# A change to a kernel

A Trainium2 kernel in raw Bass. Each change is traced through the code before it is run; then its result is given, and at the end why.

## The inputs

From the reference program:

~~~python
kernel_name = 'mk_xattn_ffn_d1_seqx_r8_b8fdf1'
~~~

The reference program's inputs, by name, type and shape:

~~~text
x: float32 [64, 64, 128]
ctx_1024: float32 [64, 64, 128]
L0_xattn_Wq: float32 [128, 128]
L0_xattn_bq: float32 [128]
L0_xattn_Wkv: float32 [256, 128]
L0_xattn_bkv: float32 [256]
L0_xattn_q_gamma: float32 [8]
L0_xattn_k_gamma: float32 [8]
L0_ffn_w1: float32 [128, 512]
L0_ffn_b1: float32 [512]
L0_ffn_w2: float32 [512, 128]
L0_ffn_b2: float32 [128]
~~~

## The kernel

This version passes the check below. Parts that the changes do not touch are left out, as marked.

~~~python
from contextlib import ExitStack
import numpy as np
import concourse.bass as bass
from concourse import mybir
F32 = mybir.dt.float32
F16 = mybir.dt.float16
I32 = mybir.dt.int32
ALU = mybir.AluOpType
ACT = mybir.ActivationFunctionType
AX = mybir.AxisListType
P = 128
BATCH, SEQ, DIM = 64, 64, 128
TOKENS = BATCH * SEQ
HEADS, DH = 16, 8
FF = 512
TILES = TOKENS // P
STEPS = TILES // 2
# ... lines 18 to 23 stand in the diff
GTOK = GT * P
CH = FF // P
UNITS = 2
# ... lines 27 to 29 left out
LN_EPS = 1e-5
# ... lines 31 to 34 left out
def xattn_ffn(nc, x_d, ctx_d, wq_d, bq_d, wkv_d, bkv_d, gq_d, gk_d, w1_d, b1_d, w2_d, b2_d, out_d):
# ... lines 36 to 40 left out
    def runs(n, count):
        return not isinstance(n, int) or 0 <= n < count
    ctx = ExitStack()
    with ctx:
        def sb(name, shape, dt=F32):
            return ctx.enter_context(nc.sbuf_tensor(name, shape, dt))
# ... lines 47 to 50 left out
        ones16 = sb("ones16", [P, P], F16)
        ln_eps = sb("ln_eps", [P, 2])
# ... lines 53 to 60 left out
        wqT = sb("wqT", [P, DIM])
        wkT = sb("wkT", [P, HEADS, DH])
        wvT = sb("wvT", [P, 2, 4, 2, DH])
        bkv_rep = sb("bkv_rep", [P, 2 * DIM])
        bv_rep = sb("bv_rep", [P, 4, 2, DH])
        gq_rep = sb("gq_rep", [P, DH])
        gk_rep = sb("gk_rep", [P, DH])
        gqk = sb("gqk", [P, DH])
        w1 = sb("w1", [P, FF])
        w2 = sb("w2", [P, CH, DIM])
        B_Q, B_K, B_1, B_2, B_END = 0, DIM, 2 * DIM, 2 * DIM + FF, 3 * DIM + FF
        b_rows = sb("b_rows", [3, B_END])
        b_rest = sb("b_rest", [3, B_END])
        b_hi = sb("b_hi", [3, B_END], F16)
        b_mid = sb("b_mid", [3, B_END], F16)
        b_pick = sb("b_pick", [3, B_END])
# ... lines 77 to 88 stand in the diff
        xn = sb("xn", [P, 2, DIM])
        xcT = sb("xcT", [P, 2, 2, P])
        qk_sq = sb("qk_sq", [P, 2, 2, DIM])
        ms = sb("ms", [P, 4 * HEADS])
# ... lines 93 to 101 stand in the diff
        attn = sb("attn", [P, 2 * DIM])
        gqk_sq = sb("gqk_sq", [P, DH])
        bound_sq = sb("bound_sq", [P, 1])
        minus_max = sb("minus_max", [P, TILES * HEADS], F16)
        row_max = sb("row_max", [P, 4, KT])
        x_guard = sb("x_guard", [P, DIM])
        c_guard = sb("c_guard", [P, DIM])
        xn_guard = sb("xn_guard", [P, 1, DIM])
# ... lines 110 to 118 left out
        bank_qk = g_hi[:, 0:512]
        bank_qkT = g_hi[:, 512:1024].bitcast(F16)
        bank_o = ps("bank_o", [P, 512])
        banks_s = [ps(f"banks_s{t}", [P, 1024]) for t in range(2)]
        def bank_s(i):
# ... lines 124 to 136 stand in the diff
        def wait(eng, name, value):
            if not isinstance(value, int) or value > 0:
                eng.wait_ge(S[name], value)
        def wait_alone(eng, name, value):
            wait(eng, name, value)
            if not isinstance(value, int):
                eng.nop(nofuse=True)
# ... lines 144 to 152 left out
        def tok(step_or_group, tile, tiles_per):
            return bass.ds((step_or_group * tiles_per + tile) * P, P)
        LOOP_FROM, LOOP_TO = 2, STEPS - 4
        @block.sync
        def _(sp):
            def load_x(s):
                wait(sp, "x_loaded", s * 16)
                sp.dma_start(x_all[:, bass.ds(s * 2 * P, 2 * P)].rearrange("p (t d) -> p t d", t=2),
                             x_tok[:, bass.ds(s * 2, 2), :]).then_inc(S["x_loaded"], 16)
            def load_c(s, par):
                wait(sp, "c_loaded", s * 16)
# ... lines 164 to 170 stand in the diff
                sp.dma_start(dst, src).then_inc(S["small_loaded"], 16)
            load_c(0, 0)
# ... lines 173 to 192 left out
            with sp.Fori(0, GROUPS) as g:
                sp.wait_ge(S["y_ready"], g + 1)
                sp.dma_start(out_tok[:, bass.ds(g * GT, GT), :],
                             x_all[:, bass.ds(g * GTOK, GTOK)].rearrange("p (t d) -> p t d", t=GT)).then_inc(S["y_stored"], 16)
            sp.wait_ge(S["y_stored"], 16 * GROUPS)
        @block.gpsimd
        def _(pool):
# ... lines 200 to 202 left out
            g.affine_select(out=ident[:], in_=ident[:], compare_op=ALU.not_equal, fill=1.0, base=0,
                            pattern=[[-1, P]], channel_multiplier=1).then_inc(S["identity_ready"], 1)
# ... lines 205 to 244 stand in the diff
                if runs(s + 2, STEPS):
                    norm_x(s + 2)
                if runs(s - 2, STEPS):
# ... lines 248 to 263 stand in the diff
                    wait(pool, "blocks_set", 2 * k + half)
                    g.memset(v_blk[k][64 * half:64 * half + 64, :, :, half, DH:DH + 1].rearrange("p b q e -> p b (q e)"), 1.0).then_inc(S["blocks_set"], 1)
# ... lines 266 to 273 stand in the diff
            with pool.Fori(LOOP_FROM // 2, LOOP_TO // 2) as j:
                step(2 * j)
# ... lines 276 to 293 left out
        def _(act):
# ... lines 295 to 298 left out
            def copy_in(s):
                wait(act, "in_t", s + 1)
                wait(act, "v_proj", s)
                a.activation(xcT[:].rearrange("p a t n -> p (a t n)"), bank_in[:], ACT.Copy).then_inc(S["in_t_copied"], 1)
            def square(s):
                wait(act, "qk_proj", s + 1)
                wait(act, "ms_ready", s)
                a.activation(qk_sq[:].rearrange("p t q d -> p (t q d)"), bank_qk, ACT.Square).then_inc(S["qk_squared"], 1)
            def rms(s):
                wait(act, "ms_ready", s + 1)
                a.activation(ms_ln[:], ms[:], ACT.Ln, bias=rms_eps[:], scale=1.0 / DH).then_inc(S["ms_logged"], 1)
                wait(act, "ms_logged", s + 1)
                wait(act, "qk_normed", s)
# ... lines 312 to 344 stand in the diff
                a.activation(xcT[:, :, 0, :], bank_in[:, 0:2 * P].rearrange("p (a n) -> p a n", a=2), ACT.Copy).then_inc(S["g_in_copied"], 1)
                act.wait_ge(S["g_qk"], t + 1)
                a.activation(qk_sq[:, 0, :, :].rearrange("p q d -> p (q d)"), bank_qk[:, 0:2 * DIM], ACT.Square).then_inc(S["g_squared"], 1)
                act.wait_ge(S["g_ms"], t + 1)
                a.activation(ms_ln[:, 0:2 * HEADS], ms[:, 0:2 * HEADS], ACT.Ln, bias=rms_eps[:], scale=1.0 / DH).then_inc(S["g_logged"], 1)
                act.wait_ge(S["g_logged"], t + 1)
                a.activation(rms_inv[:, 0:2 * HEADS], ms_ln[:, 0:2 * HEADS], ACT.Exp, scale=-0.5).then_inc(S["g_rms"], 1)
# ... lines 352 to 401 left out
            def round_first(c):
                act.wait_ge(S[("h_first", "h_proj")[c]], 1)
                a.activation(hz[0][:, GTOK * c:GTOK * (c + 1)], (bank_qk, bank_in[:])[c], ACT.Identity,
                             bias=round_c[:]).then_inc(S[("hz_first", "hz_ready")[c]], 1)
            last = STEPS - 1
            step(last - 1)
            copy_parts(last)
# ... lines 409 to 416 stand in the diff
            copy_x2(1)
# ... lines 418 to 427 left out
        def _(dve):
            v = nc.vector
            for dst, value in ((rms_eps, RMS_EPS), (round_c, ROUND), (round_out, ROUND / FIX),
                               (gelu_lo, -ROUND / FIX), (gelu_hi, (SEG - ROUND) / FIX)):
                v.memset(dst[:], value).then_inc(S["setup_dve"], 1)
            v.memset(b_parts[:], 0.0).then_inc(S["b_zeroed"], 1)
# ... lines 434 to 489 stand in the diff
                wait(dve, "pv_done", s - 1)
                for half in range(2):
                    rows = slice(64 * half, 64 * half + 64)
                    v.tensor_tensor(v_blk[par][rows, :, :, half, 0:DH],
                                    bank_in[rows, 0:4 * 64].rearrange("p (b q d) -> p b q d", b=4, d=DH),
                                    bv_rep[rows, :, :, :].rearrange("p i g d -> p (i g) d").unsqueeze(1).to_broadcast([64, 4, PAIRS, DH]),
                                    ALU.add).then_inc(S["v_evac"], 1)
# ... lines 497 to 537 stand in the diff
                instruction.then_inc(S["setup_dve"], 1)
                done += 1
                if then:
                    dve.wait_ge(S["setup_dve"], done)
            def bias_parts(cols, stage, ready):
# ... lines 543 to 548 left out
                elif stage == 2:
                    setup(v.tensor_scalar(b_pick[:, cols], b_hi[:, cols], ident[0:3, 0:1], None, ALU.mult))
                    setup(v.scalar_tensor_tensor(b_pick[:, cols], b_mid[:, cols], ident[0:3, 1:2], b_pick[:, cols], ALU.mult, ALU.add))
# ... lines 552 to 558 stand in the diff
            setup(v.tensor_tensor(gqk[:], gq_rep[:], gk_rep[:], ALU.mult))
            v.tensor_scalar(gqk[:], gqk[:], float(DH) ** -0.5, None, ALU.mult).then_inc(S["gqk_ready"], 1)
# ... lines 561 to 590 stand in the diff
                                    banks_s[j][:].rearrange("p (i k n) -> p i k n", i=2, n=64)[:, :, 0:KT, :],
                                    AX.X, ALU.max).then_inc(S["g_max"], 1)
                dve.wait_ge(S["g_max"], 2 * t + 2)
# ... lines 594 to 600 stand in the diff
                v.tensor_scalar(w1[:], w1[:], FIX, None, ALU.mult).then_inc(S["ffn_ready"], 1)
                setup(v.tensor_scalar(b_rows[:, B_1:B_2], b_rows[:, B_1:B_2], FIX, None, ALU.mult))
# ... lines 603 to 679 left out
        def _(pe):
# ... lines 681 to 684 left out
            for c in range(2):
                last = t_.transpose(bank_qk[:, DIM * (c + 1):DIM * (c + 2)], wkv_raw[:, c, :], ident[:])
            last.then_inc(S["w_transposed"], 1)
            def bias(bank, b0, width, times):
                t_.matmul(bank.rearrange("p (t d) -> p t d", t=times), ones16[:],
                          b_parts[:, b0:b0 + width].unsqueeze(1).to_broadcast([P, times, width]), start=True, stop=False)
            def transpose_in(s, par):
                wait(pe, "c_loaded", (s + 1) * 16)
                wait(pe, "v_evac", 2 * s)
                for t in range(2):
                    last = t_.transpose(bank_in[:, P * (2 + t):P * (3 + t)], c_in[par][:, t, :], ident[:])
                last.then_inc(S["c_free"], 32 if isinstance(s, int) and s == 0 else 16)
                wait(pe, "xn_ready", s + 1)
                for t in range(2):
                    last = t_.transpose(bank_in[:, P * t:P * t + P], xn[:, t, :], ident[:])
                last.then_inc(S["in_t"], 1)
            def project_qk(s):
# ... lines 702 to 764 stand in the diff
            def out_back(s):
                wait(pe, "outT_copied", s + 1)
                for a in range(4):
# ... lines 768 to 793 stand in the diff
                t_.transpose(bank_in[:, 0:P], xn_guard[:, 0, :], ident[:])
                t_.transpose(bank_in[:, P:2 * P], c_guard[:], ident[:]).then_inc(S["g_in_t"], 1)
                pe.wait_ge(S["bqk_ready"], 1)
                bias(bank_qk[:, 0:2 * DIM], B_Q, 2 * DIM, 1)
                pe.wait_ge(S["g_in_copied"], t + 1)
# ... lines 799 to 807 stand in the diff
                last.then_inc(S["g_parts_t"], 1)
                pe.wait_ge(S["g_parts_copied"], t + 1)
                for i in range(4):
                    rg = slice(ROWS * i, ROWS * i + ROWS)
                    for k in range(KT):
                        for b in range(2):
                            cols = slice(64 * b, 64 * b + 64)
                            last = t_.matmul(bank_s(i)[cols, 64 * k:64 * k + 64], partsT[0][rg, 0, k, cols], partsT[0][rg, 1, k, cols],
                                             start=True, stop=True, tile_position=(ROWS * i, 64 * b))
                last.then_inc(S["g_scores"], 1)
# ... lines 818 to 824 stand in the diff
                step(2 * j, 0)
# ... lines 826 to 828 left out
            def transpose_x2(gr):
                wait(pe, "xn2_ready", GT * (gr + 1))
                wait(pe, "x2_t_copied", gr)
                for t in range(GT):
                    last = t_.transpose(bank_in[:, P * t:P * t + P], xn2_all[:, (GT * gr + t) * P:(GT * gr + t + 1) * P], ident[:])
                last.then_inc(S["x2_t"], 1)
            ones_row = ones16[:, 0:1].to_broadcast([P, GTOK])
            def hidden(gr, u):
                n = UNITS * gr + u
                wait(pe, "x2_t_copied", gr + 1)
                wait(pe, "hz_ready", n - 1)
                for c in range(CH // UNITS):
                    f0 = P * (CH // UNITS * u + c)
                    out = banks_s[u][:, GTOK * c:GTOK * (c + 1)]
                    t_.matmul(out, b_parts[:, B_1 + f0:B_1 + f0 + P], ones_row[:], start=True, stop=False)
                    last = t_.matmul(out, w1[:, f0:f0 + P], x2T[gr % 2][:], start=False, stop=True)
                last.then_inc(S["h_proj"], 1)
# ... lines 846 to 852 stand in the diff
                    bias(bank_o[:], B_2, DIM, GT)
                for t in range(GT):
                    out = bank_o[:, DIM * t:DIM * t + DIM]
                    for c in range(CH // UNITS):
                        last = t_.matmul(out, act_q[u][:, c, P * t:P * t + P], w2[:, CH // UNITS * u + c, :],
                                         start=False, stop=(u == UNITS - 1 and t == GT - 1 and c == CH // UNITS - 1))
                last.then_inc(S[("actq0_used", "ff_proj")[u]], 1)
# ... lines 860 to 882 left out
            pe.wait_ge(S["x2_t_copied"], 1)
            hidden_first(0)
            scores(last_step, 0)
            scores(last_step, 1)
            hidden_first(1)
# ... lines 888 to 894 stand in the diff
            out_back(last_step)
# ... lines 896 to 921 left out
~~~

## The check

Each version is built for the chip and then run in the instruction-level simulator with its race detector on. The run must end, and the outputs must be finite and agree with the reference within bounds. A version can fail by a data race, a semaphore race, a deadlock, NaN or inf, wrong values, a read of memory that it has not written, or a refusal by the build. The simulator fills memory that was never written with NaN and refuses most reads of bytes that still belong to an earlier tile.

## Change 1, to the kernel above

~~~diff
--- before.py
+++ after.py
@@ -18,6 +18,8 @@
 PAIRS = HEADS // 2
 ROWS = 32
 KT = HEADS * ROWS // P
+SIDE = 2 * HEADS * ROWS
+K_BASE = SIDE + ROWS
 VW = 16
 GT = 4
 GROUPS = TILES // GT
@@ -77,12 +79,12 @@
         b_parts = sb("b_parts", [P, B_END], F16)
         x_all = sb("x_all", [P, TOKENS])
         c_in = [sb(f"c_in{k}", [P, 2, DIM]) for k in range(2)]
-        stats = sb("stats", [P, 2, 6])
-        moments = sb("moments", [P, 2, 2])
+        stats = sb("stats", [P, 2, 3])
+        stats_guard = sb("stats_guard", [P, 6])
+        moments = sb("moments", [P, 1, 2])
         var_eps = sb("var_eps", [P, 2])
         rstd = sb("rstd", [P, 2])
-        stats2 = sb("stats2", [P, 2, 6])
-        moments2 = sb("moments2", [P, 2, 2])
+        stats2 = sb("stats2", [P, 2, 3])
         var_eps2 = sb("var_eps2", [P, 2])
         rstd2 = sb("rstd2", [P, 2])
         xn2_all = sb("xn2_all", [P, TOKENS])
@@ -93,9 +95,18 @@
         ms_ln = sb("ms_ln", [P, 4 * HEADS])
         rms_inv = sb("rms_inv", [P, 4 * HEADS])
         qk_hat = sb("qk_hat", [P, 2, 2, DIM])
-        parts = sb("parts", [P, 2, 2, HEADS, 4, DH], F16)
+        parts = sb("parts", [P, 2 * K_BASE + 32], F16)
+        def side(which):
+            return parts[:, K_BASE * which:K_BASE * which + SIDE].rearrange("p (t r) -> p t r", t=2)
+        def slot(which, n):
+            return parts[:, K_BASE * which:K_BASE * which + SIDE].rearrange("p (g s d) -> p g s d", s=4, d=DH)[:, :, n, :]
+        def both(offset, stride):
+            return parts[:, offset:offset + 2 * stride].rearrange("p (w r) -> p w r", w=2)[:, :, 0:SIDE].rearrange(
+                "p w (g s d) -> p w g s d", s=4, d=DH)
+        high_slots = both(0, K_BASE + DH)[:, :, :, 0:2, :]
+        low_slot = both(2 * DH, K_BASE - 2 * DH)[:, :, :, 0, :]
         partsT = [sb(f"partsT{t}", [P, 2, KT, P], F16) for t in range(2)]
-        probs = [sb(f"probs{i}", [P, 2, 2, P]) for i in range(4)]
+        probs = [sb(f"probs{t}", [P, 4, 2, P]) for t in range(2)]
         v_blk = [sb(f"v_blk{k}", [P, 4, PAIRS, 2, VW]) for k in range(2)]
         outT = sb("outT", [P, 2, 2, P])
         den_inv = sb("den_inv", [P, 2 * HEADS])
@@ -124,13 +135,13 @@
             return banks_s[i // 2][:, 512 * (i % 2):512 * (i % 2 + 1)]
         names = """wqkv_loaded small_loaded ffw_loaded identity_set identity_ready consts_set consts_ready
             b_zeroed v_zeroed parts_zeroed blocks_set w_transposed w_ready setup_dve gqk_ready bqk_ready ffn_ready
-            x_loaded c_loaded c_free ln_stats ln_moments ln_var ln_rstd xn_centred xn_ready
+            x_loaded c_loaded c_free ln_stats ln_var ln_rstd xn_centred xn_ready
             in_t in_t_copied qk_proj qk_squared ms_ready ms_logged rms_ready qk_normed q_scaled
-            hi_ready hi2_ready lo_ready parts_t parts_t_copied0 parts_t_copied1 scores_ready probs_ready v_proj v_evac
+            hi_ready shift_ready lo_ready parts_t parts_t_copied0 parts_t_copied1 scores_ready probs_ready v_proj v_evac
             pv_done outT_copied out_back den_ready attn_ready x1_ready
             bound_sq_ready g_done g_loaded g_stats g_moments g_var g_rstd g_centred g_xn g_in_t g_in_copied
             g_qk g_squared g_ms g_logged g_rms g_normed g_scaled g_high g_parts_t g_parts_copied g_scores g_max
-            ln2_stats ln2_moments ln2_var ln2_rstd xn2_ready x2_t x2_t_copied h_first hz_first h_proj hz_ready
+            ln2_stats ln2_var ln2_rstd xn2_ready x2_t x2_t_copied h_first hz_first h_proj hz_ready
             seg_ready frac_ready glo_ready ghi_ready rise_ready slope_done gelu0_done gelu1_done actq0_ready actq1_ready
             actq0_used ff_proj ffr_ready y_ready y_stored""".split()
         S = {n: ctx.enter_context(nc.semaphore(n)) for n in names}
@@ -164,7 +175,12 @@
                 wait(sp, "c_free", s * 16 if not isinstance(s, int) or s > 1 else 0)
                 sp.dma_start(c_in[par][:], c_tok[:, bass.ds(s * 2, 2), :]).then_inc(S["c_loaded"], 16)
             load_x(0)
-            for dst, src in ((b_rows[:, B_Q:B_K], bq_d.unsqueeze(0).to_broadcast([3, DIM])),
+            for gg in range(2):
+                for half in range(2):
+                    at = B_Q + 64 * gg + 32 * half
+                    sp.dma_start(b_rows[:, at:at + 32].rearrange("p (i d) -> p i d", d=DH),
+                                 bq_d[64 * gg:64 * gg + 64].rearrange("(i f d) -> f i d", f=2, d=DH)[half].unsqueeze(0).to_broadcast([3, 4, DH])).then_inc(S["small_loaded"], 16)
+            for dst, src in (
                              (bkv_rep[:], bkv_d.unsqueeze(0).to_broadcast([P, 2 * DIM])),
                              (gq_rep[:], gq_d.unsqueeze(0).to_broadcast([P, DH])),
                              (gk_rep[:], gk_d.unsqueeze(0).to_broadcast([P, DH]))):
@@ -205,40 +221,38 @@
             g.memset(ln_eps[:], LN_EPS).then_inc(S["consts_set"], 1)
             g.memset(minus_half[:], -0.5).then_inc(S["consts_set"], 1)
             pool.wait_ge(S["consts_set"], 2)
-            def layer_norm(out, x, n, sems, count):
+            def layer_norm(out, x, mean, spread, times, n, sems, count):
                 var_done, rstd_done, centred, done = (S[name] for name in sems)
-                g.tensor_tensor(var_eps[:, 0:n], moments[:, 0:n, 1], ln_eps[:, 0:n], ALU.add).then_inc(var_done, 1)
-                g.tensor_tensor(out, x.rearrange("p (t d) -> p t d", t=n),
-                                moments[:, 0:n, 0:1].to_broadcast([P, n, DIM]), ALU.subtract).then_inc(centred, 1)
+                g.tensor_scalar(var_eps[:, 0:n], spread, times, LN_EPS, ALU.mult, ALU.add).then_inc(var_done, 1)
+                g.tensor_tensor(out, x.rearrange("p (t d) -> p t d", t=n), mean.to_broadcast([P, n, DIM]), ALU.subtract).then_inc(centred, 1)
                 pool.wait_ge(var_done, count)
                 g.tensor_tensor(rstd[:, 0:n], var_eps[:, 0:n], minus_half[:, 0:n], ALU.pow).then_inc(rstd_done, 1)
                 pool.wait_ge(centred, count)
                 pool.wait_ge(rstd_done, count)
                 g.tensor_tensor(out, out, rstd[:, 0:n].unsqueeze(2).to_broadcast([P, n, DIM]), ALU.mult).then_inc(done, 1)
             def norm_x(s):
-                wait(pool, "ln_moments", 2 * s + 2)
-                wait(pool, "in_t", s)
-                layer_norm(xn[:], x_all[:, bass.ds(s * 2 * P, 2 * P)], 2, ("ln_var", "ln_rstd", "xn_centred", "xn_ready"), s + 1)
+                wait(pool, "ln_stats", s + 1)
+                wait_alone(pool, "in_t", s)
+                layer_norm(xn[:], x_all[:, bass.ds(s * 2 * P, 2 * P)], stats[:, :, 1:2], stats[:, :, 2], 1.0 / DIM, 2,
+                           ("ln_var", "ln_rstd", "xn_centred", "xn_ready"), s + 1)
             def rstd_x2(s):
-                wait(pool, "ln2_moments", 2 * s + 2)
-                wait(pool, "xn2_ready", 2 * s)
-                g.tensor_tensor(var_eps2[:], moments2[:, :, 1], ln_eps[:], ALU.add).then_inc(S["ln2_var"], 1)
+                wait(pool, "ln2_stats", s + 1)
+                wait_alone(pool, "xn2_ready", 2 * s)
+                g.tensor_scalar(var_eps2[:], stats2[:, :, 2], 1.0 / DIM, LN_EPS, ALU.mult, ALU.add).then_inc(S["ln2_var"], 1)
                 pool.wait_ge(S["ln2_var"], s + 1)
                 g.tensor_tensor(rstd2[:], var_eps2[:], minus_half[:], ALU.pow).then_inc(S["ln2_rstd"], 1)
             def scale_q(s):
                 wait(pool, "qk_normed", s + 1)
-                q = qk_hat[:, :, 0, :].rearrange("p t (h d) -> p t h d", d=DH)
-                g.tensor_tensor(q, q, gqk[:, :].unsqueeze(1).unsqueeze(1).to_broadcast([P, 2, HEADS, DH]),
+                q = qk_hat[:, 0, :, :].rearrange("p t (h d) -> p (t h) d", d=DH)
+                g.tensor_tensor(q, q, gqk[:, :].unsqueeze(1).to_broadcast([P, 2 * HEADS, DH]),
                                 ALU.mult).then_inc(S["q_scaled"], 1)
             def lows(s):
                 wait(pool, "hi_ready", s + 1)
                 wait(pool, "parts_t", 2 * s)
-                for which, slot in ((0, 1), (1, 2)):
-                    g.tensor_tensor(parts[:, :, which, :, slot, :],
-                                    qk_hat[:, :, which, :].rearrange("p t (h d) -> p t h d", d=DH),
-                                    parts[:, :, which, :, 0, :], ALU.subtract).then_inc(S["lo_ready"], 1)
+                g.tensor_tensor(low_slot, qk_hat[:].rearrange("p w t (h d) -> p w (t h) d", d=DH), high_slots[:, :, :, 0, :],
+                                ALU.subtract).then_inc(S["lo_ready"], 1)
             def residual(s):
-                wait(pool, "attn_ready", 2 * (s + 1))
+                wait(pool, "attn_ready", s + 1)
                 xs = x_all[:, bass.ds(s * 2 * P, 2 * P)]
                 g.tensor_tensor(xs, xs, attn[:], ALU.add).then_inc(S["x1_ready"], 1)
             def step(s):
@@ -248,16 +262,16 @@
                     rstd_x2(s - 2)
                 if runs(s + 1, STEPS):
                     scale_q(s + 1)
-                    lows(s + 1)
                 if runs(s - 1, STEPS):
                     residual(s - 1)
+                if runs(s + 1, STEPS):
+                    lows(s + 1)
             g.tensor_copy(ident16[:], ident[:]).then_inc(S["consts_ready"], 1)
             g.memset(ones16[:], 1.0).then_inc(S["consts_ready"], 1)
             step(-2)
-            g.memset(parts[:, :, :, :, :, :].rearrange("p t q h s d -> p (t q h s d)"), 0.0).then_inc(S["parts_zeroed"], 1)
+            g.memset(parts[:], 0.0).then_inc(S["parts_zeroed"], 1)
             pool.wait_ge(S["parts_zeroed"], 1)
-            for t in range(2):
-                g.memset(parts[:, t, 1, :, 3, 0:1].rearrange("p h e -> p (h e)"), 1.0).then_inc(S["parts_zeroed"], 1)
+            g.memset(slot(1, 3)[:, :, 0], 1.0).then_inc(S["parts_zeroed"], 1)
             pool.wait_ge(S["v_zeroed"], 2)
             for k in range(2):
                 for half in range(2):
@@ -266,8 +280,8 @@
             pool.wait_ge(S["blocks_set"], 4)
             pool.wait_ge(S["gqk_ready"], 1)
             def guard(t):
-                pool.wait_ge(S["g_moments"], t + 1)
-                layer_norm(xn_guard[:], x_guard[:], 1, ("g_var", "g_rstd", "g_centred", "g_xn"), t + 1)
+                wait_alone(pool, "g_moments", t + 1)
+                layer_norm(xn_guard[:], x_guard[:], moments[:, :, 0:1], moments[:, :, 1], 1.0, 1, ("g_var", "g_rstd", "g_centred", "g_xn"), t + 1)
             guarded(pool, guard)
             for s in range(-1, LOOP_FROM):
                 step(s)
@@ -312,33 +326,30 @@
                 a.activation(rms_inv[:], ms_ln[:], ACT.Exp, scale=-0.5).then_inc(S["rms_ready"], 1)
             def copy_parts(s):
                 wait(act, "parts_t", 2 * s + 1)
-                wait(act, "scores_ready", 4 * s)
+                wait(act, "scores_ready", 2 * s - 1)
                 a.activation(partsT[0][:].rearrange("p q k n -> p (q k n)"), bank_qkT, ACT.Copy).then_inc(S["parts_t_copied0"], 1)
             def copy_outT(s):
                 wait(act, "pv_done", s + 1)
                 wait(act, "out_back", s)
                 a.activation(outT[:].rearrange("p t g n -> p (t g n)"), bank_o[:], ACT.Copy).then_inc(S["outT_copied"], 1)
-            def exps(s, i):
-                wait(act, "scores_ready", 4 * s + i + 1)
+            def exps(s, t):
+                wait(act, "scores_ready", 2 * s + t + 1)
                 wait(act, "pv_done", s)
-                a.activation(probs[i][:].rearrange("p t g n -> p (t g n)"), bank_s(i), ACT.Exp).then_inc(S["probs_ready"], 1)
+                a.activation(probs[t][:].rearrange("p i g n -> p (i g n)"), banks_s[t][:], ACT.Exp).then_inc(S["probs_ready"], 1)
             def step(s):
                 if runs(s + 1, STEPS):
                     square(s + 1)
+                if runs(s - 1, STEPS):
+                    copy_outT(s - 1)
+                if runs(s + 1, STEPS):
+                    rms(s + 1)
                 if runs(s, STEPS):
                     copy_parts(s)
-                if runs(s + 1, STEPS):
-                    rms(s + 1)
-                if runs(s - 1, STEPS):
-                    copy_outT(s - 1)
+                if runs(s + 2, STEPS):
+                    copy_in(s + 2)
                 if runs(s, STEPS):
                     exps(s, 0)
                     exps(s, 1)
-                if runs(s + 2, STEPS):
-                    copy_in(s + 2)
-                if runs(s, STEPS):
-                    exps(s, 2)
-                    exps(s, 3)
             act.wait_ge(S["setup_dve"], 5)
             def guard(t):
                 act.wait_ge(S["g_in_t"], t + 1)
@@ -409,8 +420,8 @@
             copy_x2(0)
             copy_outT(last - 1)
             round_first(0)
-            for i in range(4):
-                exps(last, i)
+            exps(last, 0)
+            exps(last, 1)
             round_first(1)
             copy_outT(last)
             a.preload_act_table(ACT.Gelu)
@@ -434,56 +445,44 @@
             for k in range(2):
                 v.memset(v_blk[k][:, :, :, :, :].rearrange("p b q h e -> p (b q h e)"), 0.0).then_inc(S["v_zeroed"], 1)
             v.memset(minus_max[:], 0.0).then_inc(S["g_done"], 1)
+            def by_token(s):
+                return x_all[:, bass.ds(s * 2 * P, 2 * P)].rearrange("p (t d) -> p d t", t=2)
             def ln_statistics(s):
                 wait(dve, "x_loaded", (s + 1) * 16)
-                for t in range(2):
-                    v.bn_stats(stats[:, t, :], x_all[:, tok(s, t, 2)]).then_inc(S["ln_stats"], 1)
-            def ln_aggregate(s):
                 wait(dve, "xn_ready", s)
-                wait_alone(dve, "ln_stats", 2 * s + 2)
-                for t in range(2):
-                    v.bn_aggr(moments[:, t, :], stats[:, t, :]).then_inc(S["ln_moments"], 1)
+                v.bn_stats(stats[:].rearrange("p t e -> p (t e)"), by_token(s)).then_inc(S["ln_stats"], 1)
             def ln2_statistics(s):
                 wait(dve, "x1_ready", s + 1)
-                wait(dve, "ln2_moments", 2 * s)
-                for t in range(2):
-                    v.bn_stats(stats2[:, t, :], x_all[:, tok(s, t, 2)]).then_inc(S["ln2_stats"], 1)
                 wait(dve, "xn2_ready", 2 * s)
-                wait_alone(dve, "ln2_stats", 2 * s + 2)
-                for t in range(2):
-                    v.bn_aggr(moments2[:, t, :], stats2[:, t, :]).then_inc(S["ln2_moments"], 1)
+                v.bn_stats(stats2[:].rearrange("p t e -> p (t e)"), by_token(s)).then_inc(S["ln2_stats"], 1)
             def norm_x2(s):
-                wait(dve, "ln2_moments", 2 * s + 2)
                 wait(dve, "ln2_rstd", s + 1)
                 for t in range(2):
-                    v.tensor_scalar(xn2_all[:, tok(s, t, 2)], x_all[:, tok(s, t, 2)], moments2[:, t, 0:1], rstd2[:, t:t + 1],
+                    v.tensor_scalar(xn2_all[:, tok(s, t, 2)], x_all[:, tok(s, t, 2)], stats2[:, t, 1:2], rstd2[:, t:t + 1],
                                     ALU.subtract, ALU.mult).then_inc(S["xn2_ready"], 1)
             def mean_square(s):
                 wait(dve, "qk_squared", s + 1)
                 wait(dve, "ms_logged", s)
-                v.tensor_reduce(ms[:], qk_sq[:].rearrange("p t q (h d) -> p (t q h) d", d=DH), AX.X, ALU.add).then_inc(S["ms_ready"], 1)
+                v.tensor_reduce(ms[:], qk_sq[:].rearrange("p w t (h d) -> p (w t h) d", d=DH), AX.X, ALU.add).then_inc(S["ms_ready"], 1)
             def normalise(s):
                 wait(dve, "rms_ready", s + 1)
-                wait(dve, "lo_ready", 2 * s)
-                wait(dve, "hi2_ready", 3 * s)
-                v.tensor_tensor(qk_hat[:].rearrange("p t q (h d) -> p (t q h) d", d=DH),
+                wait(dve, "lo_ready", s)
+                wait(dve, "hi_ready", s)
+                v.tensor_tensor(qk_hat[:].rearrange("p w t (h d) -> p (w t h) d", d=DH),
                                 bank_qk.rearrange("p (e d) -> p e d", d=DH),
                                 rms_inv[:].unsqueeze(2).to_broadcast([P, 4 * HEADS, DH]), ALU.mult).then_inc(S["qk_normed"], 1)
             def highs(s):
                 if isinstance(s, int) and s == 0:
-                    dve.wait_ge(S["parts_zeroed"], 3)
+                    dve.wait_ge(S["parts_zeroed"], 2)
                 wait(dve, "q_scaled", s + 1)
                 wait(dve, "parts_t", 2 * s)
-                hat = qk_hat[:].rearrange("p t q (h d) -> p (t q) h d", d=DH)
-                v.tensor_copy(parts[:, :, :, :, 0, :].rearrange("p t q h d -> p (t q) h d"), hat).then_inc(S["hi_ready"], 1)
-                v.tensor_copy(parts[:, :, 0, :, 3, 0].rearrange("p t (k i) -> p t k i", i=4),
-                              minus_max[:, bass.ds(s * 2 * HEADS, 2 * HEADS)].rearrange("p (t i k) -> p t k i", t=2, i=4)).then_inc(S["hi2_ready"], 1)
-                for which, slot in ((0, 2), (1, 1)):
-                    v.tensor_copy(parts[:, :, which, :, slot, :],
-                                  qk_hat[:, :, which, :].rearrange("p t (h d) -> p t h d", d=DH)).then_inc(S["hi2_ready"], 1)
+                hat = qk_hat[:].rearrange("p w t (h d) -> p w (t h) d", d=DH)
+                v.tensor_copy(high_slots, hat.unsqueeze(3).to_broadcast([P, 2, 2 * HEADS, 2, DH])).then_inc(S["hi_ready"], 1)
+                v.tensor_copy(slot(0, 3)[:, :, 0].rearrange("p (t k i) -> p t k i", t=2, i=4),
+                              minus_max[:, bass.ds(s * 2 * HEADS, 2 * HEADS)].rearrange("p (t i k) -> p t k i", t=2, i=4)).then_inc(S["shift_ready"], 1)
             def copy_parts(s):
                 wait(dve, "parts_t", 2 * s + 2)
-                wait(dve, "scores_ready", 4 * s)
+                wait(dve, "scores_ready", 2 * s)
                 v.tensor_copy(partsT[1][:].rearrange("p q k n -> p (q k n)"), bank_qkT).then_inc(S["parts_t_copied1"], 1)
             def bias_v(s, par):
                 wait(dve, "v_proj", s + 1)
@@ -497,41 +496,39 @@
             def heads_out(s):
                 wait(dve, "out_back", s + 1)
                 wait(dve, "x1_ready", s)
-                o = bank_o[:].rearrange("p (a i h e) -> p a i h e", i=4, h=2, e=VW)
-                v.reciprocal(den_inv[:], bank_o[:].rearrange("p (c e) -> p c e", e=VW)[:, :, DH]).then_inc(S["den_ready"], 1)
+                o = bank_o[:].rearrange("p (c e) -> p c e", e=VW)
+                v.reciprocal(den_inv[:], o[:, :, DH]).then_inc(S["den_ready"], 1)
                 wait(dve, "den_ready", s + 1)
-                for half in range(2):
-                    v.tensor_tensor(attn[:].rearrange("p (a h i d) -> p a h i d", h=2, i=4, d=DH)[:, :, half],
-                                    o[:, :, :, half, 0:DH],
-                                    den_inv[:].rearrange("p (a i h) -> p a i h", i=4, h=2)[:, :, :, half].unsqueeze(3).to_broadcast([P, 4, 4, DH]),
-                                    ALU.mult).then_inc(S["attn_ready"], 1)
+                v.tensor_tensor(attn[:].rearrange("p (c d) -> p c d", d=DH), o[:, :, 0:DH],
+                                den_inv[:].unsqueeze(2).to_broadcast([P, 2 * HEADS, DH]), ALU.mult).then_inc(S["attn_ready"], 1)
             def step(s, par):
                 if runs(s + 1, STEPS):
                     mean_square(s + 1)
                 if runs(s - 2, STEPS):
                     ln2_statistics(s - 2)
                 if runs(s + 1, STEPS):
+                    bias_v(s + 1, 1 - par)
                     normalise(s + 1)
+                if runs(s - 1, STEPS):
+                    heads_out(s - 1)
                 if runs(s, STEPS):
                     copy_parts(s)
                 if runs(s + 1, STEPS):
-                    bias_v(s + 1, 1 - par)
                     highs(s + 1)
                 if runs(s - 2, STEPS):
                     norm_x2(s - 2)
-                if runs(s - 1, STEPS):
-                    heads_out(s - 1)
                 if runs(s + 3, STEPS):
                     ln_statistics(s + 3)
-                    ln_aggregate(s + 3)
             step(-3, 1)
             dve.wait_ge(S["w_transposed"], 1)
-            v.tensor_copy(wqT[:], bank_qk[:, 0:DIM]).then_inc(S["w_ready"], 1)
+            for gg in range(2):
+                v.tensor_copy(wqT[:].rearrange("p (g f i d) -> p g i f d", g=2, f=2, d=DH)[:, gg],
+                              bank_qk[:, 64 * gg:64 * gg + 64].rearrange("p (i f d) -> p i f d", f=2, d=DH)).then_inc(S["w_ready"], 1)
             for gg in range(2):
                 kvT = bank_qk[:, DIM + DIM * gg:2 * DIM + DIM * gg].rearrange("p (h d e) -> p h d e", d=DH, e=2)
-                v.tensor_copy(wkT[:, 8 * gg:8 * gg + 8, :], kvT[:, :, :, 0]).then_inc(S["w_ready"], 1)
                 for half in range(2):
-                    v.tensor_copy(wvT[:, half, :, gg, :], kvT[:, 4 * half:4 * half + 4, :, 1]).then_inc(S["w_ready"], 1)
+                    v.tensor_copy(wkT[:, 8 * gg + 4 * half:8 * gg + 4 * half + 4, :], kvT[:, half::2, :, 0]).then_inc(S["w_ready"], 1)
+                    v.tensor_copy(wvT[:, half, :, gg, :], kvT[:, half::2, :, 1]).then_inc(S["w_ready"], 1)
             done = 5
             def setup(instruction, then=True):
                 nonlocal done
@@ -552,7 +549,7 @@
                 else:
                     v.scalar_tensor_tensor(b_parts[0:3, cols], b_rest[:, cols], ident[0:3, 2:3], b_pick[:, cols],
                                            ALU.mult, ALU.add).then_inc(S[ready], 1)
-            dve.wait_ge(S["small_loaded"], 16 * 4)
+            dve.wait_ge(S["small_loaded"], 16 * 7)
             dve.wait_ge(S["identity_ready"], 1)
             dve.wait_ge(S["b_zeroed"], 1)
             kv = bkv_rep[:].rearrange("p (h d e) -> p h d e", d=DH, e=2)
@@ -561,30 +558,34 @@
             dve.wait_ge(S["gqk_ready"], 1)
             setup(v.tensor_tensor(gqk_sq[:], gqk[:], gqk[:], ALU.mult))
             v.tensor_reduce(bound_sq[:], gqk_sq[:], AX.X, ALU.max).then_inc(S["bound_sq_ready"], 1)
-            setup(v.tensor_copy(b_rows[:, B_K:B_1].rearrange("p (h d) -> p h d", d=DH), kv[0:3, :, :, 0]))
+            for gg in range(2):
+                for half in range(2):
+                    at = B_K + 64 * gg + 32 * half
+                    setup(v.tensor_copy(b_rows[:, at:at + 32].rearrange("p (i d) -> p i d", d=DH), kv[0:3, 8 * gg + half:8 * gg + 8:2, :, 0]),
+                          then=(gg == 1 and half == 1))
             for stage in range(4):
                 bias_parts(slice(B_Q, B_1), stage, "bqk_ready")
             for half in range(2):
                 rows = slice(64 * half, 64 * half + 64)
                 for gg in range(2):
-                    h0 = 8 * gg + 4 * half
-                    setup(v.tensor_copy(bv_rep[rows, :, gg, :], kv[rows, h0:h0 + 4, :, 1]), then=(half == 1 and gg == 1))
+                    setup(v.tensor_copy(bv_rep[rows, :, gg, :], kv[rows, 8 * gg + half:8 * gg + 8:2, :, 1]), then=(half == 1 and gg == 1))
             def guard(t):
                 dve.wait_ge(S["g_loaded"], 2 * 16 * t + 32)
-                v.bn_stats(stats[:, 0, :], x_guard[:]).then_inc(S["g_stats"], 1)
+                v.bn_stats(stats_guard[:], x_guard[:]).then_inc(S["g_stats"], 1)
                 wait_alone(dve, "g_stats", t + 1)
-                v.bn_aggr(moments[:, 0, :], stats[:, 0, :]).then_inc(S["g_moments"], 1)
+                v.bn_aggr(moments[:, 0, :], stats_guard[:]).then_inc(S["g_moments"], 1)
                 dve.wait_ge(S["g_squared"], t + 1)
                 v.tensor_reduce(ms[:, 0:2 * HEADS], qk_sq[:, 0, :, :].rearrange("p q (h d) -> p (q h) d", d=DH), AX.X, ALU.add).then_inc(S["g_ms"], 1)
                 dve.wait_ge(S["g_rms"], t + 1)
-                hat = qk_hat[:, 0, :, :].rearrange("p q (h d) -> p (q h) d", d=DH)
+                hat = qk_hat[:, 0, :, :].rearrange("p t (h d) -> p (t h) d", d=DH)
                 v.tensor_tensor(hat, bank_qk[:, 0:2 * DIM].rearrange("p (e d) -> p e d", d=DH),
                                 rms_inv[:, 0:2 * HEADS].unsqueeze(2).to_broadcast([P, 2 * HEADS, DH]), ALU.mult).then_inc(S["g_normed"], 1)
                 dve.wait_ge(S["g_normed"], t + 1)
                 q = hat[:, 0:HEADS, :]
                 v.tensor_tensor(q, q, gqk[:, :].unsqueeze(1).to_broadcast([P, HEADS, DH]), ALU.mult).then_inc(S["g_scaled"], 1)
                 dve.wait_ge(S["g_scaled"], t + 1)
-                v.tensor_copy(parts[:, 0, :, :, 0, :].rearrange("p q h d -> p (q h) d"), hat).then_inc(S["g_high"], 1)
+                for which in range(2):
+                    v.tensor_copy(slot(which, 1)[:, 0:HEADS, :], hat[:, HEADS * which:HEADS * which + HEADS, :]).then_inc(S["g_high"], 1)
                 dve.wait_ge(S["g_scores"], t + 1)
                 for j in range(2):
                     v.tensor_reduce(row_max[:, 2 * j:2 * j + 2, :],
@@ -594,7 +595,7 @@
                 v.tensor_scalar(minus_max[:, bass.ds(t * HEADS, HEADS)], row_max[:].rearrange("p i k -> p (i k)"),
                                 -1.0, LOWEST_SHIFT, ALU.mult, ALU.max).then_inc(S["g_done"], 1)
             dve.wait_ge(S["xn_ready"], 1)
-            dve.wait_ge(S["parts_zeroed"], 3)
+            dve.wait_ge(S["parts_zeroed"], 2)
             guarded(dve, guard)
             def ffn_weights():
                 dve.wait_ge(S["ffw_loaded"], 16 * 4)
@@ -702,63 +703,62 @@
                 if isinstance(s, int) and s == 0:
                     pe.wait_ge(S["bqk_ready"], 1)
                 wait(pe, "qk_normed", s)
-                bias(bank_qk, B_Q, 2 * DIM, 2)
+                t_.matmul(bank_qk.rearrange("p (w t d) -> p w t d", w=2, t=2), ones16[:],
+                          b_parts[:, B_Q:B_1].rearrange("p (w d) -> p w d", w=2).unsqueeze(2).to_broadcast([P, 2, 2, DIM]), start=True, stop=False)
                 wait(pe, "in_t_copied", s + 1)
                 for t in range(2):
                     for which, w in ((0, wqT[:]), (1, wkT[:].rearrange("p h d -> p (h d)"))):
-                        out = bank_qk[:, DIM * (2 * t + which):DIM * (2 * t + which + 1)]
+                        out = bank_qk[:, DIM * (2 * which + t):DIM * (2 * which + t + 1)]
                         last = t_.matmul(out, xcT[:, which, t, :], w, start=False, stop=(t == 1 and which == 1))
                 last.then_inc(S["qk_proj"], 1)
             def project_v(s):
                 wait(pe, "in_t_copied", s + 1)
-                for half in range(2):
-                    w = wvT[:, half, :, :, :].rearrange("p i g d -> p (i g d)")
-                    for b in range(4):
+                for b in range(4):
+                    for half in range(2):
+                        w = wvT[:, half, :, :, :].rearrange("p i g d -> p (i g d)")
                         last = t_.matmul(bank_in[64 * half:64 * half + 64, 64 * b:64 * b + 64],
                                          xcT[:, 1, b // 2, 64 * (b % 2):64 * (b % 2) + 64], w, start=True, stop=True)
                 last.then_inc(S["v_proj"], 1)
             def transpose_parts(s, t):
                 if t == 0:
                     wait(pe, "hi_ready", s + 1)
-                    wait(pe, "hi2_ready", 3 * s + 3)
-                    wait(pe, "lo_ready", 2 * s + 2)
+                    wait(pe, "shift_ready", s + 1)
+                    wait(pe, "lo_ready", s + 1)
                 if t == 0:
                     wait(pe, "parts_t_copied1", s)
                 else:
                     wait(pe, "parts_t_copied0", s + 1)
                 for which in range(2):
-                    rows = parts[:, t, which, :, :, :].rearrange("p h s d -> p (h s d)")
+                    rows = side(which)[:, t, :]
                     for k in range(KT):
                         c0 = (which * KT + k) * P
                         last = t_.transpose(bank_qkT[:, c0:c0 + P], rows[:, P * k:P * k + P], ident16[:])
                 last.then_inc(S["parts_t"], 1)
             def scores(s, t):
                 wait(pe, ("parts_t_copied0", "parts_t_copied1")[t], s + 1)
+                wait(pe, "probs_ready", 2 * s + t - 1)
                 for i in range(4):
-                    if t == 0:
-                        wait(pe, "probs_ready", 4 * s + i - 3)
                     rg = slice(ROWS * i, ROWS * i + ROWS)
                     for k in range(KT):
                         half, gg = k % 2, k // 2
                         for b in range(2):
-                            cols, c0 = slice(64 * b, 64 * b + 64), (2 * t + gg) * P + 64 * b
-                            last = t_.matmul(bank_s(i)[64 * half:64 * half + 64, c0:c0 + 64],
+                            cols, c0 = slice(64 * b, 64 * b + 64), (2 * i + gg) * P + 64 * b
+                            last = t_.matmul(banks_s[t][64 * half:64 * half + 64, c0:c0 + 64],
                                              partsT[t][rg, 1, k, cols], partsT[t][rg, 0, k, cols],
                                              start=True, stop=True, tile_position=(ROWS * i, 64 * half))
-                    if t == 1:
-                        last.then_inc(S["scores_ready"], 1)
+                last.then_inc(S["scores_ready"], 1)
             def times_v(s, t, par):
+                wait(pe, "probs_ready", 2 * s + t + 1)
                 if t == 0:
-                    wait(pe, "probs_ready", 4 * s + 4)
                     wait(pe, "v_evac", 2 * s + 2)
-                    wait(pe, "attn_ready", 2 * s)
+                    wait(pe, "attn_ready", s)
                 for gg in range(2):
                     for b in range(2):
                         for i in range(4):
                             c0 = (2 * t + gg) * P + 64 * b
                             last = t_.matmul(bank_o[ROWS * i:ROWS * i + ROWS, c0:c0 + 64],
                                              v_blk[par][:, 2 * t + b, 2 * i + gg, :, :].rearrange("p h e -> p (h e)"),
-                                             probs[i][:, t, gg, 64 * b:64 * b + 64],
+                                             probs[t][:, i, gg, 64 * b:64 * b + 64],
                                              start=True, stop=True, tile_position=(0, ROWS * i))
                 if t == 1:
                     last.then_inc(S["pv_done"], 1)
@@ -768,26 +768,24 @@
                     last = t_.transpose(bank_o[:, P * a:P * a + P], outT[:, a // 2, a % 2, :], ident[:])
                 last.then_inc(S["out_back"], 1)
             def step(s, par):
+                if runs(s - 1, STEPS):
+                    times_v(s - 1, 0, 1 - par)
+                    times_v(s - 1, 1, 1 - par)
+                if runs(s + 1, STEPS):
+                    project_v(s + 1)
                 if runs(s, STEPS):
                     transpose_parts(s, 0)
                 if runs(s - 1, STEPS):
-                    times_v(s - 1, 0, 1 - par)
-                if runs(s + 1, STEPS):
-                    project_v(s + 1)
+                    out_back(s - 1)
+                if runs(s + 2, STEPS):
+                    transpose_in(s + 2, par)
                 if runs(s, STEPS):
                     transpose_parts(s, 1)
-                if runs(s - 1, STEPS):
-                    times_v(s - 1, 1, 1 - par)
-                if runs(s, STEPS):
                     scores(s, 0)
                     scores(s, 1)
                 if runs(s + 2, STEPS):
-                    transpose_in(s + 2, par)
-                if runs(s - 1, STEPS):
-                    out_back(s - 1)
-                if runs(s + 2, STEPS):
                     project_qk(s + 2)
-            pe.wait_ge(S["w_ready"], 7)
+            pe.wait_ge(S["w_ready"], 10)
             pe.wait_ge(S["consts_ready"], 2)
             def guard(t):
                 pe.wait_ge(S["g_xn"], t + 1)
@@ -799,9 +797,9 @@
                 t_.matmul(bank_qk[:, 0:DIM], xcT[:, 0, 0, :], wqT[:], start=False, stop=False)
                 t_.matmul(bank_qk[:, DIM:2 * DIM], xcT[:, 1, 0, :], wkT[:].rearrange("p h d -> p (h d)"),
                           start=False, stop=True).then_inc(S["g_qk"], 1)
-                pe.wait_ge(S["g_high"], t + 1)
+                pe.wait_ge(S["g_high"], 2 * t + 2)
                 for which in range(2):
-                    rows = parts[:, 0, which, :, :, :].rearrange("p h s d -> p (h s d)")
+                    rows = side(which)[:, 0, :]
                     for k in range(KT):
                         c0 = (which * KT + k) * P
                         last = t_.transpose(bank_qkT[:, c0:c0 + P], rows[:, P * k:P * k + P], ident16[:])
@@ -818,7 +816,7 @@
             guarded(pe, guard)
             for s in range(-2, LOOP_FROM):
                 if s == 0:
-                    pe.wait_ge(S["parts_zeroed"], 3)
+                    pe.wait_ge(S["parts_zeroed"], 2)
                     pe.wait_ge(S["blocks_set"], 4)
                 step(s, s % 2)
             with pe.Fori(LOOP_FROM // 2, LOOP_TO // 2) as j:
@@ -846,7 +844,7 @@
             def down(gr, u):
                 if u == 0:
                     if gr == 0:
-                        pe.wait_ge(S["attn_ready"], 2 * STEPS)
+                        pe.wait_ge(S["attn_ready"], STEPS)
                     wait(pe, "y_ready", gr)
                 wait(pe, f"actq{u}_ready", gr + 1)
                 if u == 0:
@@ -888,7 +886,7 @@
             out_back(last_step - 1)
             for t in range(2):
                 times_v(last_step, t, 1)
-            pe.wait_ge(S["probs_ready"], 4 * STEPS)
+            pe.wait_ge(S["probs_ready"], 2 * STEPS)
             hidden(0, 1)
             pe.wait_ge(S["hz_ready"], 1)
             transpose_x2(1)
~~~

### Trace

1. Hunks in order.
- Constants: SIDE = 1024, K_BASE = 1056.
- Buffers: stats and stats2 become [P,2,3]; moments becomes [P,1,2]; moments2 is dropped; stats_guard is new; parts is flat with 2144 columns; probs goes from four by i to two by t.
- Semaphores: ln_moments, ln2_moments and hi2_ready go; shift_ready comes.
- SP: bq arrives in four DMAs.
- Pool: layer_norm uses tensor_scalar; lows is one instruction and residual comes before it.
- ACT: exps per t, step reordered.
- DVE: bn_stats over interleaved tokens, heads permuted, highs merged, heads_out merged, step reordered.
- PE: bank_qk is w-major; scores go to banks_s[t]; times_v reads probs[t]; step reordered; counts change.

2. Do the parts views stay in bounds and pair properly? `both(0, K_BASE + DH)` covers 0:2128 with stride 1064, so it writes Q slots 0,1 and K slots 1,2. `both(2 * DH, K_BASE - 2 * DH)` covers 16:2096 with stride 1040, so its second half starts at 1056, K slot 0. The dot product is qhi·klo + qhi·khi + qlo·khi + shift·1. The last K high element ends at 1064+31·32+16 = 2072, below 2144. Pool zeroes all of parts before the first read, and `slot(1, 3)` brings parts_zeroed to 2, as awaited.

3. Does the guard read what it needs? It writes slot 1 of both sides for 16 heads; the other data slots are zero, Q slot 3 is zero and K slot 3 is one. g_high rises twice per trip, and PE waits for 2t+2. stats_guard and moments are written before use. The guard path is sound.

4. Does the head permutation hold? wqT position 8g+4f+i takes head 8g+2i+f. wkT takes `kvT[:, half::2]`, the same order. The four bq DMAs and the b_rows copies place biases likewise. wvT [half, i, gg] and bv_rep use 8gg+2i+half. Score chunk k = 2gg+half, row group i, matches the v_blk pair 2i+gg. After out_back, column 128a+32i+16h+e is token a//2, head 8(a%2)+2i+h, so `(c e)` runs in natural head order, as merged attn needs. w_ready is 2+8 = 10; small_loaded is 16·(4+3), matching 16·7.

5. Do the statistics mean the same? `by_token` interleaves the two tokens, so the even and odd triples are per-token count, mean and scaled variance, if bn_stats splits alternate elements; the code multiplies the third by 1/DIM. The Trainium skill does not give the bn_stats layout or its accepted shapes. The consumers fit that reading. Overwrite of stats waits `xn_ready, s`; overwrite of stats2 waits `xn2_ready, 2 * s`, and norm_x2's mean read precedes that count.

6. Do the merged counts protect qk_hat and parts? normalise(s) waits lo_ready s and hi_ready s, one increment each per step. highs(s) and lows(s) wait parts_t 2s. transpose_parts waits hi, shift and lo at s+1. For s = 0 those are 1, 1, 1; for s = 10 they are 11 each; for the last, 31, 32 each. Both closed.

7. Can the reordered steps deadlock? Take s = 5. PE times_v(4) needs probs_ready 9 and 10, v_evac 10, attn_ready 4, all from step 4. project_v(6) needs in_t_copied 7 from ACT step 4. bias_v(6) then has v_proj 7 and pv_done 5. out_back(4) needs outT_copied 5, which ACT issues before copy_parts(5). transpose_in(7) needs v_evac 14 and xn_ready 8; Pool's norm_x(7) comes first in its step. transpose_parts(5,1) needs parts_t_copied0 6, available before. DVE heads_out(4) precedes copy_parts(5) and highs(6); Pool residual(4) precedes lows(6). No cycle appears. The same order works at s = -1 and 0 with absent parts skipped. The PE and DVE tails are partly left out and cannot be traced fully.

8. Are scores and probs protected against reuse? scores(s,0) waits probs_ready 2s-1, the count after exps(s-1,0); scores(s,1) waits 2s. copy_parts waits 2s-1 and 2s for partsT[0] and partsT[1]. exps waits pv_done s before rewriting probs. Cross-engine reuse is covered.

9. What of writes within PE into the score banks? Before, `bank_s(i)` gave each row tile its own bank: i = 0..3 went to four banks. Now `c0 = (2 * i + gg) * P + 64 * b` lies in banks_s[t], 1024 fp32, two banks. For i = 0, c0 covers columns 0:256; for i = 1, columns 256:512. Both are one 2 KiB bank. i = 2 and 3 share the second. The tile positions are (0, 64·half) and (32, 64·half): different row tiles, same output quadrants.

10. Does anything order them? For t = 0, i = 0 the last matmuls are k = 2 (half 0) twice, then k = 3 (half 1) twice; i = 1 begins with k = 0 (half 0). No wait or increment stands between; the sole `then_inc` now follows the i loop. The Trainium skill (PSUM) states that different row tiles may not access one bank at the same time and that software must synchronise them. The TensorE page says matmuls in distinct tiles overlap, with starts about 4 ns apart, and end in program order; that order is no exclusion. The k = 2 stream of 64 columns can still be writing when i = 1, k = 0 begins in the same bank and quadrants. Disjoint columns do not help, as collisions are by bank and quadrant.

11. Are the other PE writes alike? times_v uses tile (0, 32i) with outputs in distinct quadrants of bank_o, all rows: one row tile, allowed. The guard still uses bank_s(i), one bank per row tile. project_v alternates column halves, allowed. Only scores has the fault.

12. Are the new operands legal? high_slots has four free dims (w, g, s, d) with a broadcast source, mergeable to three on each side separately; low_slot has three. Pool touches only SBUF. The DMA pieces have 8-element contiguous runs.

13. Weighing: layouts, counts and waits close. The outstanding fault is two row tiles writing one PSUM bank in scores, met at the first scores(0,0) and again every step. The forecast is a bank conflict between unordered matmuls; its doubt is whether the race detector tracks pairs within PE. The interleaved bn_stats shape is a lesser risk.

Verdict before the run: it fails with a data race (chance of passing: 45 in 100).

### Result

The version failed with a data race.

~~~text
PsumBankConflict: PSUM bank conflict (core 0): PE WRITE(banks_s0) and the earlier PE WRITE(banks_s0) both use PSUM bank 4, partitions 0-31, and nothing orders them: the earlier instruction is PE instruction #63 and engine PE is only synchronized with PE instructions through #45. PSUM collision: two Tensor Engine matmuls from different row tiles (stationary operands at SBUF partitions 0 and 32, tiling mode 32x64) write the same PSUM bank quadrant (partitions 0-63 and 0-63) without ordering. The PE array runs different row tiles of one tiling mode concurrently; on trn2 this is NRT error 1004 (PSUM_COLLISION) at 4 or more fp32 columns per matmul and silently wrong sums at 1-2 columns.
Prior Instruction I-1829 :  PE Matmult out=[dt.float32@banks_s0_set+192:[[1024, 64], [1, 64]]] in=[dt.float16@partsT0_set+320:[[1024, 32], [1, 64]], dt.float16@partsT0_set+832:[[1024, 32], [1, 64]]] start_tensor_calc=True stop_tensor_calc=True tile_size=(32, 64) tile_position=(0, 0) 
Current Instruction I-1832 :  PE Matmult out=[dt.float32@banks_s0_set+256:[[1024, 64], [1, 64]]] in=[dt.float16@partsT0_set+32768:[[1024, 32], [1, 64]], dt.float16@partsT0_set+33280:[[1024, 32], [1, 64]]] start_tensor_calc=True stop_tensor_calc=True tile_size=(32, 64) tile_position=(32, 0) 
~~~

## Trying a fix

Steps 9 and 10 found this fault. I-1829 is `i = 0`, `k = 2`, `b = 1` at `banks_s0` column 192; I-1832 is `i = 1`, `k = 0`, `b = 0` at column 256. Row tiles 0 and 32 share PSUM bank 4, partitions 0-31, with no wait that covers PE instructions after #45.

~~~diff
--- before.py
+++ after.py
@@ -138,5 +138,5 @@
             x_loaded c_loaded c_free ln_stats ln_var ln_rstd xn_centred xn_ready
             in_t in_t_copied qk_proj qk_squared ms_ready ms_logged rms_ready qk_normed q_scaled
-            hi_ready shift_ready lo_ready parts_t parts_t_copied0 parts_t_copied1 scores_ready probs_ready v_proj v_evac
+            hi_ready shift_ready lo_ready parts_t parts_t_copied0 parts_t_copied1 row_tiles_done scores_ready probs_ready v_proj v_evac
             pv_done outT_copied out_back den_ready attn_ready x1_ready
             bound_sq_ready g_done g_loaded g_stats g_moments g_var g_rstd g_centred g_xn g_in_t g_in_copied
@@ -738,5 +738,7 @@
                 wait(pe, ("parts_t_copied0", "parts_t_copied1")[t], s + 1)
                 wait(pe, "probs_ready", 2 * s + t - 1)
-                for i in range(4):
+                for i in (0, 2, 1, 3):
+                    if i == 1:
+                        wait(pe, "row_tiles_done", 2 * s + t + 1)
                     rg = slice(ROWS * i, ROWS * i + ROWS)
                     for k in range(KT):
@@ -747,4 +749,6 @@
                                              partsT[t][rg, 1, k, cols], partsT[t][rg, 0, k, cols],
                                              start=True, stop=True, tile_position=(ROWS * i, 64 * half))
+                    if i == 2:
+                        last.then_inc(S["row_tiles_done"], 1)
                 last.then_inc(S["scores_ready"], 1)
             def times_v(s, t, par):
~~~

Row tiles 0 and 2 write different banks, and matmuls complete in order, so the increment on the last matmul of `i = 2` covers both before `i = 1` and `i = 3` reuse those banks. One increment per call makes the awaited count `2 * s + t + 1`, and the next increment follows that wait. Column addresses and `scores_ready` keep their meaning. The remaining risks are wrong values from the interleaved `bn_stats` and an ordering fault in the left-out tails; both look smaller than the fault cured. Chance of passing: 80 in 100.

The patched version deadlocked.

~~~text
DeadlockException: Deadlock detected!
simulate(): machine quiescent with 6 timeline(s) still parked — deadlock:
  Core 0: DVE waits for PE, PE waits for DVE.
  The program has branches, so an instruction said to be still to come may never run.
  Core 0: DVE is stuck at I-1378 (EventSemaphore, just before kernel.py:500): out_back (Sem147) is 14 and must be >= 15. PE I-3006 (Matmult, kernel.py:772) would add 1, but comes 38 instructions after I-2966, where PE is stuck; 1 more instruction would add to it.
  Core 0: PE is stuck at I-2966 (EventSemaphore, just before kernel.py:748): parts_t_copied1 (Sem139) is 15 and must be >= 16. DVE I-1384 (TensorCopy, kernel.py:486) would add 1, but comes 4 instructions after I-1378, where DVE is stuck.
[cut]
~~~

### A second try, on top of the first

The first fault is gone: the run passed the score conflicts and reached the tail, where a second fault that it hid shows. DVE waits for `out_back` 15, the wait of `heads_out(14)`; PE stands in `scores` on `parts_t_copied1` 16, which `scores(last_step, 1)` needs. The change moved `heads_out(s - 1)` above `copy_parts(s)` in the DVE `step`, so DVE copies `partsT[1]` only after `out_back(14)`. The printed PE tail still issues `out_back(last_step - 1)` after both scores and `hidden_first(1)`, which closes the cycle. The message is cut after the PE entry; the DVE tail is left out, and likely uses `step(last)`. The repair must issue `out_back(14)` before `scores(last_step, 1)`. Moving it above both scores keeps the DVE order of the change and matches the PE `step`.

~~~diff
--- before.py
+++ after.py
@@ -885,8 +885,8 @@
             pe.wait_ge(S["x2_t_copied"], 1)
             hidden_first(0)
+            out_back(last_step - 1)
             scores(last_step, 0)
             scores(last_step, 1)
             hidden_first(1)
-            out_back(last_step - 1)
             for t in range(2):
                 times_v(last_step, t, 1)
~~~

The moved `out_back` needs `outT_copied` 15. ACT issues `copy_outT(last - 1)` before `round_first(0)` and `exps(last, 0)`, after `copy_x2(0)`, whose count PE has already awaited, so no wait on the last scores lies in front. `heads_out(14)` can then finish and `copy_parts(15)` follow. `bank_o` keeps its guards. Left-out tail lines may hold another cycle, and final values are still unseen, in particular those resting on the interleaved statistics. Chance of passing: 80 in 100.

The patched version passed the check.

The first repair was run alone and cleared the bank conflict; the second was run only on top of it. The patched version was not run on a chip. The second try says that the repair must move `out_back(14)`; putting `copy_parts(s)` back ahead of `heads_out(s - 1)` on DVE would break this cycle too, but would take back part of the change's order. The wait on `row_tiles_done` cures the bank fault and keeps the per-`t` layout. It also holds `i = 1` for `i = 2`, which is in another bank. The left-out tail lines stay a guess, the `step(last)` that the second try calls likely included. The printed code shows no other place to mend.

## Why change 1 failed

The deciding rule comes from the Trainium skill's PSUM page: different row tiles may not write one bank × quadrant at the same time, and software must order them. Before the change `bank_s(i)` gave each row tile its own bank, and the two values of `t` shared it within one row tile.

The second fault follows another rule: two engines that each wait for an increment which the other issues later never move on. When a step is reordered on one engine, the unrolled tail of its partner has to be checked against the new order. Before the change the DVE `step` issued `copy_parts(s)` ahead of `heads_out(s - 1)`, so a late `out_back` in the PE tail held up nothing that the last scores needed.

A chip would be harmed by the first fault too: the skill page measures error 1004 at 4 or more columns, and these matmuls have 64. This kernel on a chip: not run.

The trace in hindsight. The forecast was right about the first failure. Steps 9 and 10 decided it.

Step 6 is false: "the last, 31, 32 each". TILES is 32 and STEPS is 16, so the last s is 15 and the counts are 16.

Step 7 is false: "all from step 4". v_evac 10 comes from `bias_v(4)`, issued in DVE step 3. Its "No cycle appears" holds for the steps it followed, but not for the tail, where the second fault lay. It left the PE and DVE tails open, yet the order of `scores(last_step, 1)` and `out_back(last_step - 1)` in the PE tail is printed and could have been set against the new DVE step.

Step 13 is false where it says that the waits close: those of the tail formed a cycle. Its doubt whether pairs within PE are tracked is settled by the first message. Step 5 guessed the `bn_stats` layout; the patched version passed with `by_token` untouched, so the interleaved shape is accepted and its values agree in this check.

To carry over. When a change regroups matmul outputs so that a PSUM bank is indexed by something other than the row tile, compute bank and quadrant for the matmuls with different `tile_position` rows and look for a wait between them; disjoint columns and in-order completion do not keep them apart. When it also reorders an engine's step, check the new order against each partner's unrolled head and tail, as well as against the partner's step.
